# A change to a kernel

A Trainium2 kernel in raw Bass. Each change is traced through the code before it is run; then its result is given, and at the end why.

## The inputs

From the reference program:

~~~python
kernel_name = 'mk_adj_resnorm_d1_adj_256_2992c4'
_drawn_inputs = setup_inputs
def setup_inputs(seed: int = 0):
    np.random.seed(seed)
    _w = jnp.asarray
    def _rec_inputs():
        import jax
        import jax.numpy as jnp
        _gk = jax.random.key(seed)
        x = -0.000929 + 1 * jax.random.normal(jax.random.fold_in(_gk, 1), (8192, 256), jnp.float32)
        _a = jax.random.bernoulli(jax.random.fold_in(_gk, 2), 0.000976562, (8192, 8192))
        _a = jnp.logical_or(_a, jnp.swapaxes(_a, -1, -2))
        _a = jnp.logical_or(_a, jnp.eye(8192, dtype=bool))
        adj = _a.astype(jnp.int32)
        return x, adj
    x, adj = _rec_inputs()
    def _L0_gnn_setup():
        import jax, jax.numpy as jnp
        import numpy as np
        N = 4096
        IN_F = 256
        OUT_F = 64
        HEADS = 4
        NEG_SLOPE = 0.2
        key = jax.random.key(seed)
        k1, k2, k3, k4 = jax.random.split(key, 4)
        x = jax.random.normal(k1, (N, IN_F), dtype=jnp.float32)
        W = jax.random.normal(k2, (HEADS, IN_F, OUT_F), dtype=jnp.float32) * (1.0 / np.sqrt(IN_F))
        a = jax.random.normal(k3, (HEADS, 2 * OUT_F), dtype=jnp.float32) * (1.0 / np.sqrt(2 * OUT_F))
        adj_matrix = jax.random.randint(k4, (N, N), 0, 2, dtype=jnp.int32)
        return {'x': x, 'W': W, 'a': a, 'adj_matrix': adj_matrix}
    _L0_gnn_all = _L0_gnn_setup()
    _L0_gnn_in = {k: v for k, v in _L0_gnn_all.items() if k in ('W', 'a', )}
    del _L0_gnn_all
    return {
        "x": x,
        "adj": adj,
        "L0_gnn_W": _L0_gnn_in["W"],
        "L0_gnn_a": _L0_gnn_in["a"],
    }
def setup_inputs(seed=0):
    import zlib
    import numpy as np
    out = dict(_drawn_inputs(seed))
    spreads = {}
    factors = {}
    for name, (base, spread) in spreads.items():
        noise = np.random.default_rng([zlib.crc32(name.encode()), seed]).standard_normal(out[name].shape)
        drawn = base * np.exp(spread * noise) if base else spread * noise
        out[name] = jnp.asarray(drawn.astype(out[name].dtype))
    for name, factor in factors.items():
        out[name] = (out[name] * factor).astype(out[name].dtype)
    return out
~~~

## The kernel

This version passes the check below. Parts that the changes do not touch are left out, as marked.

~~~python
import concourse.bass as bass
from concourse import mybir
from contextlib import ExitStack
def gat_residual_norm(nc: bass.Bass, x: bass.AP, adj: bass.AP, W: bass.AP, a: bass.AP, out: bass.AP):
    fp32 = mybir.dt.float32
    fp16 = mybir.dt.float16
    fp8 = mybir.dt.float8e5
    fp8e4 = mybir.dt.float8e4
    u32 = mybir.dt.uint32
    i32 = mybir.dt.int32
    i8 = mybir.dt.int8
    u8 = mybir.dt.uint8
    ALU = mybir.AluOpType
    ACT = mybir.ActivationFunctionType
    AX = mybir.AxisListType
    RMAX = bass.bass_isa.ReduceOp.max
    P = 128
    N, F = x.shape
    H, _, O = W.shape
    B = 4
    T = 8
    CW = B * P
    RW = T * P
    NG = N // CW
    NC = N // RW
    NP = NC * H
    R = N // P
    KF = F // P
# ... lines 29 to 38 stand in the diff
    EPS = 1e-5
    LOW = 2.0 ** 14
    EDGE = (0x40404040, 0x04040404)
    assert N % RW == 0 and F == KF * P and H == 4 and H * O == F and NG % NB == 0
    ctx = ExitStack()
    with ctx:
        def sb(name, shape, dt):
            return ctx.enter_context(nc.sbuf_tensor(name, shape, dt))
        def sem(name):
            return ctx.enter_context(nc.semaphore(name))
        AT = sb("AT", [P, NG, B, 2, P], u32)
        raw = sb("raw", [P, 4, B, CW], i32)
        nat = sb("nat", [P, 2, CW, B], u8)
        d_all = sb("d_all", [P, R, H], fp32)
        ab = sb("ab", [P, R, H, 2], fp32)
        ident = sb("ident", [P, P], fp32)
        mx = sb("mx", [P, H], fp32)
# ... lines 56 to 65 left out
        big = sb("big", [P, 26224], fp32)
        def words(start, n):
            return big[:, start:start + n]
        sgn = words(0, 4096).bitcast(i8).rearrange("p (n b i) -> p n b i", n=NB, b=B)
        srow = words(4096, 2048).rearrange("p (n i) -> p n i", n=2)
        neg = words(6144, 4096).bitcast(fp8).rearrange("p (n b i) -> p n b i", n=NB, b=B)
        VR = 10240
        Vr = words(VR, 8320).bitcast(fp16)
        u = words(18560, 1040).rearrange("p (q v) -> p q v", v=VO)
        y = [words(start, 2048).rearrange("p (t f) -> p t f", t=T) for start in (19600, 21648)]
        XW = B * F
# ... lines 77 to 85 stand in the diff
        xg = [late[:, n * XW:(n + 1) * XW].rearrange("p (b f) -> p b f", b=B) for n in range(NX)]
        UW = B * H * VO
        U1, U2 = [[late[:, n * UW:(n + 1) * UW].rearrange("p (h b v) -> p h b v", b=B, h=H) for n in ns] for ns in ((0, 1), (2, 3))]
        acc = ctx.enter_context(nc.psum_tensor("acc", [P, 6, 512], fp32))
        tp = ctx.enter_context(nc.psum_tensor("tp", [P, 2, 512], fp32))
        s_dram = nc.dram_tensor("s_rows", [H, N], fp32, kind="Internal").ap()
        v_dram = nc.dram_tensor("v_parts", [H, NG, P, SV], fp16, kind="Internal").ap()
        w_in = sem("w_in")
        a_in = sem("a_in")
        x_in = [sem(f"x_in{n}") for n in range(NX)]
        ident_set = sem("ident_set")
        prod_done = sem("prod_done")
        wx_done = sem("wx_done")
        xTp_done = sem("xTp_done")
        xT_done = sem("xT_done")
        thin_done = sem("thin_done")
        sd_done = sem("sd_done")
        sdT_done = sem("sdT_done")
        s_kept = sem("s_kept")
        proj_done = sem("proj_done")
        mx_done = sem("mx_done")
# ... lines 107 to 112 left out
        s_out = [sem(f"s_out{n}") for n in range(NS)]
# ... lines 114 to 121 left out
        tp_done = sem("tp_done")
        at_done = sem("at_done")
# ... lines 124 to 138 left out
        added = sem("added")
# ... lines 140 to 150 left out
        adj_v = adj.rearrange("(c p t) (g w) -> c g p t w", p=P, t=B, w=CW)
        x_v = x.rearrange("(g b p) f -> g p b f", p=P, b=B)
        res_v = x.rearrange("(c t p) f -> c p t f", p=P, t=T)
        out_v = out.rearrange("(c t p) f -> c p t f", p=P, t=T)
        s_v = s_dram.rearrange("h (c w) -> h c w", w=RW)
# ... lines 156 to 158 left out
        dflat = d_all[:, :, :].rearrange("p r h -> p (r h)")
        pair = tp[:, :, :].rearrange("p n i -> p (n i)")
        def word(t, n):
            return t[:, n].rearrange("p b i -> p (b i)").bitcast(u32)
        def edges(g):
            return AT[:, g].rearrange("p b s i -> p (b s i)")
        def xt_of(n):
            return acc[:, 2 * n:2 * n + 2, :].rearrange("p k n -> p (k n)").rearrange("p (b h o) -> p h b o", b=B, h=H)
        def e_row(e, g):
            return e[:, g * B:(g + 1) * B, :].rearrange("p b h -> p h b")
        def e_of(e, g):
            return e_row(e, g).unsqueeze(3).broadcast_to([P, H, B, O])
# ... lines 171 to 175 left out
            q = t * 2 + cd
            return q // 3, (q % 3) * 2 * VO
        PIECES = ((0, 6), (6, 12), (12, 15), (15, 16))
        PART_OF_ROWS = (0, 0, 0, 1, 1, 1, 2, 2)
        def acc_piece(piece, part):
            q0, q1 = PIECES[piece]
            n = min(3, q1 - q0)
            v = acc[:, q0 // 3:(q1 + 2) // 3, 0:n * 2 * VO].rearrange("p k (s n) -> p k s n", s=n)
            return v[:, :, :, part * VO:(part + 1) * VO]
        def u_piece(piece):
# ... lines 186 to 204 stand in the diff
            return v_out[stage(g)], 16 * (g // 3 + 1)
# ... lines 206 to 217 stand in the diff
        def _(sp):
            for k in range(KF):
                sp.dma_start(Wx[:, k, 0:F].rearrange("p (h o) -> p h o", h=H),
                             W[:, k * P:(k + 1) * P, :].rearrange("h p o -> p h o")).then_inc(w_in, 16)
            sp.dma_start(aB, a.rearrange("(q h) n -> q h n", q=1).broadcast_to([P, H, 2 * O])).then_inc(a_in, 16)
            def load(c, u):
                sp.wait_ge(conv_done, c * UN + u + 1)
                sp.dma_start(raw[:, u % 4], adj_v[2 * c + u % 2, u // 2]).then_inc(raw_in[u % 4], 16)
            def load_x(g):
                sp.dma_start(xg[g % NX], x_v[g]).then_inc(x_in[g % NX], 16)
            def load_rows(c, h):
                sp.dma_start(srow[:, h % 2, :], s_v[h, c].partition_broadcast(P)).then_inc(row_in[h % 2], 16)
            def load_V(h, g):
# ... lines 231 to 243 stand in the diff
                sp.dma_start(v_dram[:, g].rearrange("h p v -> p h v"),
                             Vst[stage(g)].rearrange("p h b v -> p h (b v)")).then_inc(v_out[stage(g)], 16)
                for k in made_with(g):
                    load(0, k + 4)
                if g == 6:
                    for n in range(NS):
                        sp.wait_ge(s_out[n], 16 * NG // NS)
                    sp.wait_ge(proj_done, 6)
                    load_rows(0, 0)
                for q in range(NG):
# ... lines 254 to 261 left out
            def chunk(c, first=False, more=2):
                for h in range(H):
                    for g in range(NG):
                        s = h * NG + g
                        z = s - 2
                        if not (first and z < 0) and not (more == 0 and h == H - 1 and g >= 2):
                            sp.wait_ge(sums_done, 4 * NG * c + z + 5)
                            load_V((z // NG + 1) % H, z % NG)
                        if g == 3 and h < H - 1:
                            load_rows(c, h + 1)
                        if g == 3 and h == H - 1 and more:
                            load_rows(c + 1, 0)
                        for k in made_at(first, s):
                            ahead = (k + 4) // UN + 1
                            if ahead <= more:
                                load(c + ahead, (k + 4) % UN)
            chunk(0, first=True)
            with sp.Fori(1, NC - 2) as c:
                chunk(c)
            chunk(NC - 2, more=1)
            chunk(NC - 1, more=0)
        @block.gpsimd
        def _(pool):
            nc.gpsimd.memset(ident[:, :], 0.0).then_inc(ident_set, 1)
            pool.wait_ge(ident_set, 1)
            nc.gpsimd.affine_select(out=ident[:, :], in_=ident[:, :], compare_op=ALU.not_equal, fill=1.0,
                                    base=0, pattern=[[-1, P]], channel_multiplier=1).then_inc(ident_set, 1)
            nc.gpsimd.memset(half[:, :], -0.5).then_inc(ident_set, 1)
            pool.wait_ge(mx_done, 1)
            nc.gpsimd.partition_all_reduce(M[:, :], mx[:, :], P, RMAX).then_inc(M_done, 1)
            pool.wait_ge(scaled, 2)
            for g in range(NG):
                if g > 1:
                    pool.wait_ge(lo_done, g - 1)
                nc.gpsimd.tensor_copy(U1[g % 2][:, :, :, O], e_row(e1, g)).then_inc(ecol_done, 1)
                nc.gpsimd.tensor_copy(U2[g % 2][:, :, :, O], e_row(e2, g)).then_inc(ecol_done, 1)
            def load_res(c, n):
                pool.dma_start(y[n], res_v[c]).then_inc(res_in[n], 16)
            def deviation(c):
                pool.wait_ge(mv_done, c + 1)
                pool.sem_inc(pool_passed, 1)
                nc.gpsimd.tensor_scalar(rstd[:, :], mv[:, :, 1], EPS, None, ALU.add).then_inc(pow_done, 1)
                pool.wait_ge(pow_done, 2 * c + 1)
                nc.gpsimd.tensor_tensor(out=rstd[:, :], in0=rstd[:, :], in1=half[:, :], op=ALU.pow).then_inc(pow_done, 1)
                nc.gpsimd.tensor_scalar(shift[:, :], mv[:, :, 0], -1.0, None, ALU.mult).then_inc(shift_done, 1)
                pool.wait_ge(pow_done, 2 * c + 2)
                pool.wait_ge(shift_done, 2 * c + 1)
                nc.gpsimd.tensor_tensor(out=shift[:, :], in0=shift[:, :], in1=rstd[:, :], op=ALU.mult).then_inc(shift_done, 1)
# ... lines 310 to 319 left out
            def shares(p):
                w = ab[:, p // H * T:(p // H + 1) * T, p % H, :]
                pool.wait_ge(u_done, 3 * p + 6)
                nc.gpsimd.tensor_tensor(out=wden[:, :, :], in0=sums4()[:, :, :, O], in1=w, op=ALU.mult).then_inc(wden_done, 1)
                pool.wait_ge(wden_done, p + 1)
                nc.gpsimd.tensor_tensor(out=den[:, :], in0=wden[:, :, 0], in1=wden[:, :, 1], op=ALU.add).then_inc(den_done, 1)
                pool.wait_ge(rden_done, p + 1)
                nc.gpsimd.tensor_tensor(out=share[:, :, :], in0=w, in1=rden[:, :].unsqueeze(2).broadcast_to([P, T, 2]),
                                        op=ALU.mult).then_inc(share_done, 1)
            for c in range(NC):
                if c:
                    shares(c * H - 1)
                if c > 1:
                    store(c - 2, c % 2)
                    pool.wait_ge(out_done, 16 * (c - 1))
                    load_res(c, c % 2)
                shares(c * H)
                if c:
                    deviation(c - 1)
                shares(c * H + 1)
                shares(c * H + 2)
            store(NC - 2, (NC - 2) % 2)
            deviation(NC - 1)
            store(NC - 1, (NC - 1) % 2)
# ... lines 344 to 352 stand in the diff
                                     ACT.Copy).then_inc(at_done, 1)
            for g in range(NG):
# ... lines 355 to 367 stand in the diff
            nc.scalar.activation(e1, dM, ACT.Exp).then_inc(exp_done, 1)
            nc.scalar.activation(ab[:, :, :, 0], tN, ACT.Exp)
            nc.scalar.activation(ab[:, :, :, 1], tP, ACT.Exp).then_inc(ab_done, 1)
            def sign(g, h, b):
                r = (g * B + b) * H + h
                return nc.scalar.activation(sgn[:, g % NB, b, :], srow[:, h % 2, :], ACT.Sign,
                                            bias=dflat[:, r:r + 1], scale=-1.0)
            for g in range(NG):
                n = g % 2
                act.wait_ge(U_done, 2 * g + 2)
                act.wait_ge(ecol_done, 2 * g + 2)
                if g > 2:
                    act.wait_ge(*staged(g - 3))
# ... lines 381 to 387 stand in the diff
                    keep_first(k)
                if g in SIGNS_WITH:
                    z = SIGNS_WITH[g]
                    act.wait_ge(nd_done, 1)
                    act.wait_ge(proj_done, 4)
                    act.wait_ge(row_in[0], 16)
                    for b in range(scalar_blocks(z)):
                        ins = sign(z, 0, b)
                    ins.then_inc(sgn_done, 1)
            def low(p, part):
# ... lines 398 to 401 left out
                if isinstance(p, int) and p == 0 and part == 0:
                    act.wait_ge(*staged(NG - 2))
                if part == 0:
                    act.wait_ge(added, p + 1)
                for piece in ((0,), (1,), (2, 3))[part]:
                    ins = nc.scalar.activation(u_piece(piece), acc_piece(piece, 1), ACT.Copy, scale=1.0 / LOW)
                ins.then_inc(low_done, 1)
            def normalise(c, n, ts):
                if ts:
                    act.wait_ge(shift_done, 2 * c + 2)
# ... lines 412 to 437 stand in the diff
                chunk(2 * i, 0)
                chunk(2 * i + 1, 1)
            chunk(NC - 2, 0)
            chunk(NC - 1, 1, last=True)
            for part in range(3):
                low(NP - 1, part)
            normalise(NC - 1, (NC - 1) % 2, range(T))
        @block.vector
        def _(dve):
            dve.sem_inc(conv_done, 4)
            dve.sem_inc(sums_done, 4)
            dve.sem_inc(neg_done, 4)
            dve.sem_inc(u_done, 3)
            dve.sem_inc(added, 1)
            dve.sem_inc(at_done, 2)
# ... lines 453 to 463 stand in the diff
                nc.vector.tensor_reduce(Wx[:, :, F + n * H:F + (n + 1) * H], prod, AX.X, ALU.add).then_inc(wx_done, 1)
            def convert(k, u, plane):
                dve.wait_ge(raw_in[u % 4], 16 * (k // 4) + 16 if isinstance(k, int) else 4 * (k - u % 4) + 16)
                dve.wait_ge(tp_done, k + 1)
                dve.sem_inc(dve_passed, 1)
                to = nat[:, u % 2].rearrange("p (z w) t -> p z t w", z=2)
                of = raw[:, u % 4].rearrange("p t (z w) -> p z t w", z=2)
                if plane == 0:
# ... lines 472 to 501 stand in the diff
            nc.vector.tensor_tensor(out=tM, in0=s_all, in1=Mb, op=ALU.add).then_inc(exp_in, 1)
            dve.wait_ge(exp_in, 2)
            nc.vector.tensor_scalar(dflat, dflat, -1.0, None, ALU.mult).then_inc(nd_done, 1)
            nc.vector.tensor_scalar(tN, tM, 1.0 - SLOPE, 0.0, ALU.mult, ALU.min).then_inc(exp_in, 1)
            nc.vector.tensor_scalar(tP, tM, SLOPE - 1.0, 0.0, ALU.mult, ALU.min).then_inc(exp_in, 1)
            dve.wait_ge(exp_done, 2)
            nc.vector.tensor_scalar(e1, e1, LOW, None, ALU.mult).then_inc(scaled, 1)
            nc.vector.tensor_scalar(e2, e2, LOW, None, ALU.mult).then_inc(scaled, 1)
            dve.wait_ge(scaled, 2)
            def table(g):
# ... lines 512 to 515 left out
                nc.vector.tensor_tensor(out=U1[n][:, :, :, 0:O], in0=xt_of(n), in1=e_of(e1, g), op=ALU.mult).then_inc(U_done, 1)
                nc.vector.tensor_tensor(out=U2[n][:, :, :, 0:O], in0=xt_of(n), in1=e_of(e2, g), op=ALU.mult).then_inc(U_done, 1)
            def lows(g):
                n, z = g % 2, stage(g)
                dve.wait_ge(hi_done, 2 * g + 2)
                nc.vector.scalar_tensor_tensor(out=V_part(z, 1), in0=V_part(z, 0), scalar=-LOW, in1=rows_of(U1[n]),
                                               op0=ALU.mult, op1=ALU.add)
                nc.vector.scalar_tensor_tensor(out=V_part(z, 3), in0=V_part(z, 2), scalar=-LOW, in1=rows_of(U2[n]),
                                               op0=ALU.mult, op1=ALU.add).then_inc(lo_done, 1)
            for g in range(NG):
                table(g)
                if g:
                    lows(g - 1)
                for k in made_with(g):
                    convert(k, k, 0)
# ... lines 531 to 539 stand in the diff
                ins.then_inc(cmp_done, 1)
            def masks_of(n, g, plane, cmps, kept):
                dve.wait_ge(at_done, kept)
                dve.wait_ge(cmp_done, cmps)
                dve.wait_ge(sgn_done, n + 1)
                nc.vector.scalar_tensor_tensor(out=word(sgn, g % NB), in0=word(sgn, g % NB), scalar=EDGE[plane], in1=edges(g),
                                               op0=ALU.bitwise_and, op1=ALU.bitwise_and).then_inc(pos_done, 1)
            def rest_of(n, g, plane, kept):
                dve.wait_ge(at_done, kept)
                dve.wait_ge(sums_done, n + 1)
                dve.wait_ge(pos_done, n + 1)
                nc.vector.scalar_tensor_tensor(out=word(neg, g % NB), in0=edges(g), scalar=EDGE[plane], in1=word(sgn, g % NB),
                                               op0=ALU.bitwise_and, op1=ALU.bitwise_xor).then_inc(neg_done, 1)
            def high(p, part):
                dve.wait_ge(low_done, 3 * p + part + 1)
                for piece in ((0,), (1,), (2, 3))[part]:
                    ins = nc.vector.tensor_tensor(out=u_piece(piece), in0=u_piece(piece), in1=acc_piece(piece, 0), op=ALU.add)
                ins.then_inc(u_done, 1)
# ... lines 558 to 560 left out
            def weigh(p):
                dve.wait_ge(share_done, p + 1)
                u4 = sums4()[:, :, :, 0:O]
                nc.vector.tensor_tensor(out=u4, in0=u4, in1=share[:, :, :].unsqueeze(3).broadcast_to([P, T, 2, O]),
                                        op=ALU.mult).then_inc(wu_done, 1)
            def add_pos(p, ec, eh, n):
                dve.wait_ge(res_in[n], 8 * (ec - n) + 16)
                dve.wait_ge(wu_done, p + 1)
                yh = y[n][:, :, eh * O:(eh + 1) * O]
                nc.vector.tensor_tensor(out=yh, in0=yh, in1=sums4()[:, :, 0, 0:O], op=ALU.add).then_inc(half_added, 1)
            def add_neg(p, eh, n):
                dve.wait_ge(half_added, p + 1)
# ... lines 573 to 579 stand in the diff
                dve.wait_ge(stats_done, T * c + T)
                dve.sem_inc(dve_passed, 1)
# ... lines 582 to 588 stand in the diff
                    for g in range(NG):
                        s = h * NG + g
                        n = c * H * NG + s
# ... lines 592 to 608 stand in the diff
                            elif more:
                                convert(UN * (c + 1) + k, k, 1 - plane)
                        rest_of(n, g, plane, last[g])
                        if ended:
# ... lines 613 to 635 stand in the diff
            chunk(NC - 2, 0)
            chunk(NC - 1, 1, more=False)
            for part in range(3):
                high(NP - 1, part)
            w = ab[:, R - T:R, H - 1, :]
            dve.wait_ge(u_done, 3 * NP + 3)
            nc.vector.tensor_tensor(out=wden[:, :, :], in0=sums4()[:, :, :, O], in1=w, op=ALU.mult).then_inc(wden_done, 1)
            dve.wait_ge(wden_done, NP)
            nc.vector.tensor_tensor(out=den[:, :], in0=wden[:, :, 0], in1=wden[:, :, 1], op=ALU.add).then_inc(den_done, 1)
            inverse(NP - 1)
            dve.wait_ge(rden_done, NP)
# ... lines 647 to 649 left out
            add_pos(NP - 1, NC - 1, H - 1, 1)
            add_neg(NP - 1, H - 1, 1)
            moments(NC - 1, 1, range(T))
            spread(NC - 1)
        @block.tensor
        def _(pe):
            pe.wait_ge(ident_set, 3)
            def turn_x(g):
                n = g % 2
                pe.wait_ge(x_in[g % NX], 16 * (g // NX) + 16)
                if g > 1:
                    pe.wait_ge(xT_done, g - 1)
                for k in range(KF):
# ... lines 663 to 680 stand in the diff
                if g > 1:
                    pe.wait_ge(U_done, 2 * g - 2)
                for b in range(B):
                    for k in range(KF):
                        ins = nc.tensor.matmul(acc[:, 2 * n + b // 2, b % 2 * F:b % 2 * F + F], xT[g][:, k, b, :], Wx[:, k, 0:F],
                                               start=(k == 0), stop=(k == KF - 1))
                ins.then_inc(proj_done, 1)
            def turn_alone(k):
                pe.wait_ge(conv_done, k + 5)
                pe.wait_ge(at_done, k + 1)
                for b in range(B):
                    ins = nc.tensor.transpose(tp[:, k % 2, b * P:(b + 1) * P], natw[k % 2][:, b * P:(b + 1) * P], ident[:, :])
                ins.then_inc(tp_done, 1)
            def turn_masks(k, u):
                pe.wait_ge(conv_done, k + 5)
                pe.wait_ge(at_done, k + 2 - u % 2)
                for b in range(B):
# ... lines 698 to 714 stand in the diff
                if 0 < g < NG - 1:
                    project(g + 1)
                for k in made_with(g):
                    turn_alone(k)
            def sums(p, g):
                pe.wait_ge(pos_done, p * NG + g + 1)
                pe.wait_ge(v_in[g], 16 * p + 16)
                pe.sem_inc(pe_passed, 1)
                opened = set()
                def add(b, cd, t):
                    m = (pos, neg)[cd]
# ... lines 726 to 729 left out
                    return nc.tensor.matmul(acc[:, k, o:o + 2 * VO], m[:, g % NB, b, t * P:(t + 1) * P], Vr[:, v:v + 2 * VO],
                                            start=opens, stop=False, skip_group_check=True)
                if g in (0, NG - 1):
                    pe.wait_ge(neg_done, p * NG + g + 5)
                    pe.sem_inc(pe_passed, 1)
                    for t in range(T):
# ... lines 736 to 738 left out
                        for b in range(B):
                            for cd in range(2):
                                ins = add(b, cd, t)
                        if g == NG - 1 and t in (2, 5):
                            ins.then_inc(part_done, 1)
                else:
                    for cd in range(2):
# ... lines 746 to 748 left out
                        for b in range(B):
                            for t in range(T):
                                ins = add(b, cd, t)
                ins.then_inc(sums_done, 1)
            def one_pass(p, units):
                for g in range(NG):
                    for k, u in units(g):
                        turn_masks(k, u)
                    sums(p, g)
            for g in range(NG):
                for k in made_at(True, g):
# ... lines 760 to 768 stand in the diff
_OUTS = [((8192, 256), 'float32')]
def kernel(**inputs):
    import numpy as _np
    import concourse.bacc as _bacc
    from concourse import mybir as _mybir
    from concourse.bass_utils import run_bass_kernel_spmd as _run
    nc = _bacc.Bacc("TRN2", target_bir_lowering=False, num_devices=1)
    arrays, args = {}, []
    for name in _INS:
        a = _np.ascontiguousarray(inputs[name])
# ... lines 779 to 786 left out
~~~

## The check

Each version is built for the chip and then run in the instruction-level simulator with its race detector on. The run must end, and the outputs must be finite and agree with the reference within bounds. A version can fail by a data race, a semaphore race, a deadlock, NaN or inf, wrong values, a read of memory that it has not written, or a refusal by the build. The simulator fills memory that was never written with NaN and refuses most reads of bytes that still belong to an earlier tile. The race detector takes semaphore waits and drains, with what follows from them, as order. Queue order serves between TensorE's matmuls and transposes, except in the row-tile case below; on another engine it does not order a compute instruction's write after an earlier compute instruction's read, whatever the distance. It also counts as data races, when nothing orders them, two engines on one PSUM bank and 32-partition quadrant, reads included; two matmuls from different row tiles of one tiling mode into one bank and quadrant; and two Pool instructions in which different Q7 cores both read or both write the same 16 partitions, the cores being counted from each operand's start partition. A wait on an engine's compute instruction covers its earlier compute instructions. Most reads of SBUF or PSUM bytes last written under another tensor's name are refused, padding included.

## Change 1, to the kernel above

~~~diff
--- before.py
+++ after.py
@@ -29,10 +29,11 @@
     VO = O + 1
     HV = 4 * VO
     SV = B * HV
-    WX = F + 2 * H
+    WX = F + P // 4
+    NQ = NG // 4
     NB = 4
     NX = 4
-    NS = 4
+    NS = 2
     UN = 2 * NG
     HALF = NG // 2
     SLOPE = 0.2
@@ -77,9 +78,9 @@
         xT = [words(g * XW, XW).rearrange("p (k b q) -> p k b q", k=KF, b=B) for g in range(NG)]
         Vst = [words(start, 2080).bitcast(fp16).rearrange("p (h b v) -> p h b v", h=H, b=B) for start in (16384, 18464, 24144)]
         Wx = words(20544, KF * WX).rearrange("p (k n) -> p k n", k=KF)
-        aB = words(21072, H * 2 * O).rearrange("p (h n) -> p h n", h=H)
-        prod = words(21584, KF * F).rearrange("p (k h o) -> p k h o", k=KF, h=H)
-        sd = [words(24144 + n * CW, CW)[0:2 * H, :] for n in range(NS)]
+        aB = words(21120, H * 2 * O).rearrange("p (h n) -> p h n", h=H)
+        prod = words(21632, KF * F).rearrange("p (k h o) -> p k h o", k=KF, h=H)
+        sd = [words(24144 + n * CW, CW) for n in range(NS)]
         s_all, dM, tM, tN, tP, e2 = [words(22608 + n * R * H, R * H).rearrange("p (r h) -> p r h", h=H) for n in range(6)]
         e1 = dM
         late = AT[:, HALF:NG].rearrange("p g b s i -> p (g b s i)").bitcast(fp32)
@@ -186,19 +187,14 @@
             q0, q1 = PIECES[piece]
             n = min(3, q1 - q0)
             return u[:, q0:q1, :].rearrange("p (k s) v -> p k s v", s=n)
-        def scalar_blocks(g):
-            return B - g % 2
         def made_at(first, s):
             if not first:
                 return [s // 2] if s % 2 == 0 else []
             if s < NG:
                 return [k - UN for k in range(NG, UN) if (k - NG) * 4 // 5 == s]
             return [k for k in range(UN) if k * 3 // 2 == s - NG]
-        EARLY = 6
-        def made_early(g):
-            return [k for k in range(EARLY) if 2 * k + 4 == g]
         def made_with(g):
-            return [k for k in range(EARLY, NG) if -(-(k - EARLY) * 8 // 5) == g]
+            return [g]
         def stage(g):
             return (g + 2) % 3
         def staged(g):
@@ -206,12 +202,29 @@
         def last_x_under(q):
             return min(NG, -(-(VR + (q + 1) * SV // 2) // XW)) - 1
         SIGNS_WITH = {9: 0, 11: 1, 13: 2, 15: 3}
-        def kept_alone(first, s):
-            return made_at(True, s - 2) if first and 2 <= s < NG + 2 else []
-        def kept_pair(first, s):
+        def turned_at(first, s):
             if first:
-                return [(s - NG) // 3] if s >= NG and (s - NG) % 3 == 2 else []
-            return [s // 4] if s % 4 == 3 else []
+                return [k + i for k in made_at(True, s) for i in (-1, 0) if k % 2 == 1]
+            return [s // 2 - 1, s // 2] if s % 4 == 2 else []
+        def kept_at(first, after_first, s):
+            if first:
+                return [(s - NG) // 3 - 1] if s > NG and (s - NG) % 3 == 0 else [HALF * 2 - 1] if s == H * NG - 1 else []
+            if s == 1:
+                return [] if after_first else [-1]
+            return [(s - 5) // 4] if s % 4 == 1 else []
+        def scalar_blocks(g, last=False):
+            return B - g % 2 if not last else B if g == 0 else B - 1
+        def measured_at(s, last):
+            if last:
+                return [2 * (s - 12), 2 * (s - 12) + 1] if 12 <= s < NG else []
+            steps = (13, 15, NG + 3, NG + 5, NG + 13, NG + 15, 2 * NG + 3, 2 * NG + 5)
+            return [steps.index(s)] if s in steps else []
+        def normalised_at(s, last):
+            if last:
+                steps = (NG + 8, NG + 13, 2 * NG + 3, 2 * NG + 8, 2 * NG + 13, 3 * NG + 3, 3 * NG + 8, 3 * NG + 13)
+            else:
+                steps = (3 * NG + 3, 3 * NG + 7, 3 * NG + 11, 3 * NG + 15, 4 * NG + 3, 4 * NG + 7, 4 * NG + 11, 4 * NG + 15)
+            return [steps.index(s)] if s in steps else []
         def sums4():
             return u.rearrange("p (t c) v -> p t c v", c=2)
         @block.sync
@@ -231,13 +244,10 @@
                 sp.dma_start(Vr[:, g * SV:(g + 1) * SV], v_dram[h, g]).then_inc(v_in[g], 16)
             for g in range(NX):
                 load_x(g)
-            load(0, 0)
             for g in range(NX, NG):
                 sp.wait_ge(xTp_done, g - NX + 1)
                 load_x(g)
-                if g % 2 == 1:
-                    load(0, (g - 3) // 2)
-            for k in range(NG // 2 - 1, EARLY + 4):
+            for k in range(4):
                 load(0, k)
             for g in range(NG):
                 sp.wait_ge(lo_done, g + 1)
@@ -344,9 +354,11 @@
             pool.wait_ge(out_done, 16 * NC)
         @block.scalar
         def _(act):
-            def store_s(g):
-                act.wait_ge(sd_done, g + 1)
-                act.dma_start(s_dram[:, g * CW:(g + 1) * CW], sd[g % NS][0:H, :]).then_inc(s_out[g % NS], 16)
+            def store_s(q):
+                act.wait_ge(sd_done, q + 1)
+                for z in range(4):
+                    act.dma_start(s_dram[:, (4 * q + z) * CW:(4 * q + z + 1) * CW],
+                                  sd[q % NS][z * P // 4:z * P // 4 + H, :]).then_inc(s_out[q % NS], 16)
             def keep_first(k):
                 act.wait_ge(tp_done, k + 3)
                 nc.scalar.activation(AT[:, k // 2, :, k % 2, :].bitcast(fp32), tp[:, k % 2, :].rearrange("p (b i) -> p b i", b=B),
@@ -355,13 +367,9 @@
                 act.wait_ge(xTp_done, g + 1)
                 nc.scalar.activation(xT[g].rearrange("p k b q -> p (k b q)"),
                                      acc[:, g % 2 * 2:g % 2 * 2 + 2, :].rearrange("p k n -> p (k n)"), ACT.Copy).then_inc(xT_done, 1)
-                if g:
-                    store_s(g - 1)
-                for k in made_early(g - 2):
-                    keep_first(k)
-            store_s(NG - 1)
-            for k in made_early(NG - 2):
-                keep_first(k)
+                if g > 3 and g % 4 == 3:
+                    store_s(g // 4 - 1)
+            store_s(NQ - 1)
             act.wait_ge(exp_in, 4)
             nc.scalar.activation(e2, dM, ACT.Exp, scale=SLOPE).then_inc(exp_done, 1)
             act.wait_ge(exp_done, 1)
@@ -381,7 +389,7 @@
                 elif g == 0:
                     for z in range(NS):
                         act.wait_ge(s_out[z], 16 * NG // NS)
-                    act.wait_ge(sdT_done, NG)
+                    act.wait_ge(sdT_done, NQ)
                 nc.scalar.activation(V_part(stage(g), 0), rows_of(U1[n]), ACT.Copy, scale=1.0 / LOW).then_inc(hi_done, 1)
                 nc.scalar.activation(V_part(stage(g), 2), rows_of(U2[n]), ACT.Copy, scale=1.0 / LOW).then_inc(hi_done, 1)
                 for k in made_with(g):
@@ -412,26 +420,29 @@
                 for t in ts:
                     nc.scalar.activation(y[n][:, t, :], y[n][:, t, :], ACT.Identity, bias=shift[:, t:t + 1],
                                          scale=rstd[:, t:t + 1]).then_inc(norm_done, 1)
-            def normalised_at(h, g, last):
-                if last:
-                    return [h % 2 * 4 + g // 4] if h >= 2 and g % 4 == 3 else []
-                return [(h - 2) * 3 + g // 4 - 1] if h >= 2 and g in (5, 9, 13) else []
             def chunk(c, n, first=False, second=False, last=False):
                 for h in range(H):
                     p = c * H + h
                     act.wait_ge(row_in[h % 2], 32 * c + 16 * (h // 2 + 1))
                     for g in range(len(SIGNS_WITH) if first and h == 0 else 0, NG):
+                        if first and h == 0:
+                            for k in made_at(True, g - 4):
+                                keep_first(UN + k)
                         act.wait_ge(sums_done, p * NG + g + 1)
-                        for b in range(scalar_blocks(g)):
+                        for b in range(scalar_blocks(g, last)):
                             ins = sign(g, h, b)
-                            if b == scalar_blocks(g) - 1:
+                            if b == scalar_blocks(g, last) - 1:
                                 ins.then_inc(sgn_done, 1)
                             if g == 2 and b < 3 and not (first and h == 0):
                                 low(p - 1, b)
-                        if h == 0 and g in (5, 9) and not first and not second:
-                            normalise(c - 2, n, (6 + g // 8,))
+                        if not first and not second:
+                            normalise(c - 2, n, normalised_at(H * NG + h * NG + g, False))
                         if not first:
-                            normalise(c - 1, 1 - n, normalised_at(h, g, last))
+                            normalise(c - 1, 1 - n, normalised_at(h * NG + g, last))
+                    if first and h == 0:
+                        for z in range(NG - 4, NG):
+                            for k in made_at(True, z):
+                                keep_first(UN + k)
             chunk(0, 0, first=True)
             chunk(1, 1, second=True)
             with act.Fori(1, NC // 2 - 1) as i:
@@ -453,11 +464,12 @@
             dve.sem_inc(tp_done, 2)
             dve.wait_ge(w_in, 16 * KF)
             dve.wait_ge(a_in, 16)
+            nc.vector.memset(Wx[:, :, F + 2 * H:WX], 0.0).then_inc(wx_done, 1)
             wv = Wx[:, :, 0:F].rearrange("p k (h o) -> p k h o", h=H)
             for n in range(2):
                 for k in range(KF):
                     if n and k == 0:
-                        dve.wait_ge(wx_done, 1)
+                        dve.wait_ge(wx_done, 2)
                     nc.vector.tensor_tensor(out=prod[:, k], in0=wv[:, k], in1=aB[:, :, n * O:(n + 1) * O],
                                             op=ALU.mult).then_inc(prod_done, 1)
                 dve.wait_ge(prod_done, KF * (n + 1))
@@ -472,30 +484,30 @@
                     nc.vector.tensor_scalar(to.bitcast(fp8e4), of, 0.0, 1.0, ALU.is_gt, ALU.add, saturate=False).then_inc(conv_done, 1)
                 else:
                     nc.vector.tensor_scalar(to, of, 0.0, 59.0, ALU.is_gt, ALU.add).then_inc(conv_done, 1)
-            def keep(k):
-                dve.wait_ge(tp_done, k + 3)
-                nc.vector.tensor_scalar(AT[:, k // 2, :, k % 2, :], tp[:, k % 2, :].bitcast(u32).rearrange("p (b i) -> p b i", b=B),
-                                        EDGE[0], None, ALU.bitwise_and).then_inc(at_done, 1)
             def keep_pair(k, j, plane, n, g):
                 dve.wait_ge(tp_done, k + 4)
                 z = (g - j) % NG
                 dve.wait_ge(pos_done if z == 0 else neg_done, n + 1 if z == 0 else n - z + 5)
                 nc.vector.scalar_tensor_tensor(out=edges(j), in0=edges(j), scalar=EDGE[plane], in1=pair.bitcast(u32),
                                                op0=ALU.bitwise_and, op1=ALU.bitwise_or).then_inc(at_done, 2)
-            for g in range(NG):
-                dve.wait_ge(thin_done, g + 1)
-                if g >= NS:
-                    dve.wait_ge(s_out[g % NS], 16 * (g // NS))
-                    dve.wait_ge(sdT_done, g - NS + 1)
-                nc.vector.tensor_copy(sd[g % NS], acc[0:2 * H, 4, :]).then_inc(sd_done, 1)
-                for k in made_early(g):
-                    convert(k, k, 0)
-            thin = acc[:, 5, 0:R * 2 * H].rearrange("p (r w h) -> p r w h", w=2, h=H)
-            dve.wait_ge(sdT_done, NG)
-            nc.vector.tensor_reduce(mx[:, :], thin[:, :, 1, :].rearrange("p r h -> p h r"), AX.X, ALU.max).then_inc(mx_done, 1)
-            nc.vector.tensor_copy(s_all, thin[:, :, 0, :]).then_inc(s_kept, 1)
-            nc.vector.tensor_copy(d_all[:, :, :], thin[:, :, 1, :]).then_inc(s_kept, 1)
-            dve.wait_ge(s_kept, 2)
+            def by_nodes(q):
+                dve.wait_ge(sdT_done, q + 1)
+                of = acc[:, 5, :].rearrange("p (b z n) -> p z b n", b=B, z=4)
+                nc.vector.tensor_copy(s_all[:, q * 4 * B:(q + 1) * 4 * B, :].rearrange("p (z b) h -> p z b h", b=B),
+                                      of[:, :, :, 0:H]).then_inc(s_kept, 1)
+                nc.vector.tensor_copy(d_all[:, q * 4 * B:(q + 1) * 4 * B, :].rearrange("p (z b) h -> p z b h", b=B),
+                                      of[:, :, :, H:2 * H]).then_inc(s_kept, 1)
+            for q in range(NQ):
+                dve.wait_ge(thin_done, 4 * q + 4)
+                if q >= NS:
+                    dve.wait_ge(s_out[q % NS], 64 * (q // NS))
+                    dve.wait_ge(sdT_done, q - NS + 1)
+                nc.vector.tensor_copy(sd[q % NS], acc[:, 4, :]).then_inc(sd_done, 1)
+                if q:
+                    by_nodes(q - 1)
+            by_nodes(NQ - 1)
+            dve.wait_ge(s_kept, 2 * NQ)
+            nc.vector.tensor_reduce(mx[:, :], d_all[:, :, :].rearrange("p r h -> p h r"), AX.X, ALU.max).then_inc(mx_done, 1)
             dve.wait_ge(M_done, 1)
             Mb = M[:, :].unsqueeze(1).broadcast_to([P, R, H])
             nc.vector.tensor_tensor(out=dM, in0=d_all[:, :, :], in1=Mb, op=ALU.subtract).then_inc(exp_in, 1)
@@ -531,9 +543,9 @@
             lows(NG - 1)
             dve.wait_ge(row_in[0], 16)
             dve.wait_ge(at_done, NG + 2)
-            def compares(n, g, h):
+            def compares(n, g, h, blocks):
                 dve.wait_ge(sums_done, n + 1)
-                for b in range(scalar_blocks(g), B):
+                for b in range(blocks, B):
                     r = (g * B + b) * H + h
                     ins = nc.vector.tensor_scalar(sgnu[:, g % NB, b, :], srow[:, h % 2, :], dflat[:, r:r + 1], 255.0,
                                                   ALU.is_gt, ALU.mult)
@@ -573,7 +585,8 @@
                 yh = y[n][:, :, eh * O:(eh + 1) * O]
                 nc.vector.tensor_tensor(out=yh, in0=yh, in1=sums4()[:, :, 1, 0:O], op=ALU.add).then_inc(added, 1)
             def moments(c, n, ts):
-                dve.wait_ge(added, 4 * c + 5)
+                if ts:
+                    dve.wait_ge(added, 4 * c + 5)
                 for t in ts:
                     nc.vector.bn_stats(stats[:, t, :], y[n][:, t, :]).then_inc(stats_done, 1)
             def spread(c):
@@ -582,7 +595,7 @@
                 for t in range(T):
                     ins = nc.vector.bn_aggr(mv[:, t, :], stats[:, t, :])
                 ins.then_inc(mv_done, 1)
-            def chunk(c, plane, first=False, more=True):
+            def chunk(c, plane, first=False, after_first=False, more=True):
                 last = [UN * c + 2 * g + 4 for g in range(NG)]
                 for h in range(H):
                     dve.wait_ge(row_in[h % 2], 32 * c + 16 * (h // 2 + 1))
@@ -592,17 +605,18 @@
                         p = c * H + h - 1
                         ec, eh = (c - 1, H - 1) if h == 0 else (c, h - 1)
                         ended = not (first and h == 0)
-                        masks_of(n, g, plane, c * H * HALF + h * HALF + (g + 1) // 2, last[g])
+                        masks_of(n, g, plane, c * H * HALF + h * (HALF if more else NG - 1) + ((g + 1) // 2 if more else g), last[g])
                         if ended and g == 1:
                             high(p, 0)
                         if g < NG - 1:
-                            if scalar_blocks(g + 1) < B:
-                                compares(n + 1, g + 1, h)
-                        for k in kept_alone(first, s):
-                            keep(UN + k)
-                        for j in kept_pair(first, s) if more else []:
-                            keep_pair(UN * (c + 1) + 2 * j, j, plane, n, g)
-                            last[j] = UN * (c + 1) + 2 * j + 4
+                            if scalar_blocks(g + 1, not more) < B:
+                                compares(n + 1, g + 1, h, scalar_blocks(g + 1, not more))
+                        for j in kept_at(first, after_first, s):
+                            if j < 0:
+                                keep_pair(UN * (c + 1) + 2 * j, j + NG, 1 - plane, n, g)
+                            elif more:
+                                keep_pair(UN * (c + 1) + 2 * j, j, plane, n, g)
+                                last[j] = UN * (c + 1) + 2 * j + 4
                         for k in made_at(first, s):
                             if k < 0:
                                 convert(UN * (c + 1) + k, k + UN, plane)
@@ -613,23 +627,20 @@
                             if g == 1:
                                 high(p, 1)
                                 high(p, 2)
-                            if g == 3:
+                            if g == 5:
                                 inverse(p)
-                            if g == 4:
+                            if g == 7:
                                 weigh(p)
-                            if g == 6:
+                            if g == 9:
                                 add_pos(p, ec, eh, 1 - plane if h == 0 else plane)
-                            if g == 7:
+                            if g == 11:
                                 add_neg(p, eh, 1 - plane if h == 0 else plane)
                         if not first:
-                            if h == 0 and g in (9, 11, 13, 15):
-                                moments(c - 1, 1 - plane, (g // 2 - 4,))
-                            if h == 1 and g in (8, 10, 12, 14):
-                                moments(c - 1, 1 - plane, (g // 2,))
-                            if h == 1 and g == NG - 1:
+                            moments(c - 1, 1 - plane, measured_at(s, not more))
+                            if s == (NG + 2 if not more else 2 * NG + 13):
                                 spread(c - 1)
             chunk(0, 0, first=True)
-            chunk(1, 1)
+            chunk(1, 1, after_first=True)
             with dve.Fori(1, NC // 2 - 1) as i:
                 chunk(2 * i, 0)
                 chunk(2 * i + 1, 1)
@@ -663,18 +674,21 @@
                     for b in range(B):
                         ins = nc.tensor.transpose(acc[:, 2 * n + k, b * P:(b + 1) * P], xg[g % NX][:, b, k * P:(k + 1) * P], ident[:, :])
                 ins.then_inc(xTp_done, 1)
-            def thin(g):
-                pe.wait_ge(xT_done, g + 1)
-                pe.wait_ge(sd_done, g)
+            def thin(q):
+                pe.wait_ge(xT_done, 4 * q + 4)
+                pe.wait_ge(sd_done, q)
                 for k in range(KF):
-                    ins = nc.tensor.matmul(acc[0:2 * H, 4, :], Wx[:, k, F:WX], xT[g][:, k].rearrange("p b q -> p (b q)"),
-                                           start=(k == 0), stop=(k == KF - 1))
-                ins.then_inc(thin_done, 1)
-            def turn_sd(g):
-                pe.wait_ge(sd_done, g + 1)
+                    for z in range(4):
+                        ins = nc.tensor.matmul(acc[z * P // 4:(z + 1) * P // 4, 4, :], Wx[:, k, F:WX],
+                                               xT[4 * q + z][:, k].rearrange("p b q -> p (b q)"),
+                                               start=(k == 0), stop=(k == KF - 1))
+                        if k == KF - 1:
+                            ins.then_inc(thin_done, 1)
+            def turn_sd(q):
+                pe.wait_ge(sd_done, q + 1)
+                pe.wait_ge(s_kept, 2 * q)
                 for b in range(B):
-                    o = (g * B + b) * 2 * H
-                    ins = nc.tensor.transpose(acc[:, 5, o:o + 2 * H], sd[g % NS][:, b * P:(b + 1) * P], ident[0:2 * H, 0:2 * H])
+                    ins = nc.tensor.transpose(acc[:, 5, b * P:(b + 1) * P], sd[q % NS][:, b * P:(b + 1) * P], ident[:, :])
                 ins.then_inc(sdT_done, 1)
             def project(g):
                 n = g % 2
@@ -698,17 +712,16 @@
                     o = (2 * b + u % 2) * P
                     ins = nc.tensor.transpose(pair[:, o:o + P], natw[u % 2][:, b * P:(b + 1) * P], ident[:, :])
                 ins.then_inc(tp_done, 1)
-            turn_x(0)
-            pe.wait_ge(wx_done, 2)
             for g in range(NG):
-                if g < NG - 1:
-                    turn_x(g + 1)
-                thin(g)
-                if g:
-                    turn_sd(g - 1)
-                for k in made_early(g - 1):
-                    turn_alone(k)
-            turn_sd(NG - 1)
+                turn_x(g)
+                if g == 4:
+                    pe.wait_ge(wx_done, 3)
+                if g > 4 and g % 4 == 1:
+                    thin(g // 4 - 1)
+                if g > 4 and g % 4 == 3:
+                    turn_sd(g // 4 - 1)
+            thin(NQ - 1)
+            turn_sd(NQ - 1)
             project(0)
             project(1)
             for g in range(NG):
@@ -760,9 +773,9 @@
                     turn_alone(UN + k)
                 sums(0, g)
             for h in range(1, H):
-                one_pass(h, lambda g, h=h: [(UN + k, k) for k in made_at(True, h * NG + g)])
+                one_pass(h, lambda g, h=h: [(UN + k, k) for k in turned_at(True, h * NG + g)])
             for p in range(H, NP - H):
-                one_pass(p, lambda g: [((p + H) * HALF + g // 2, g // 2)] if g % 2 == 0 else [])
+                one_pass(p, lambda g: [((p + H) * HALF + k, k) for k in turned_at(False, g)])
             for p in range(NP - H, NP):
                 one_pass(p, lambda g: [])
 _INS = ['x', 'adj', 'L0_gnn_W', 'L0_gnn_a']
~~~

### Trace

**Step 1. Inventory.**
- Constants: WX 264→288, NQ=4, NS 4→2. With N=8192: NG=16, NC=8, H=4, UN=32, HALF=8, NP=32.
- `big` map: aB and prod move, and sd takes 128 partitions.
- Schedules: `made_early` and EARLY go, and `made_with(g)` becomes `[g]`. New are `turned_at`, `kept_at`, `scalar_blocks(g, last)`, `measured_at` and `normalised_at`.
- sync: the early raw loads become four.
- scalar: `store_s` per quad (sd, s_out), fewer early keeps, `keep_first(UN+k)` in chunk 0 (tp, AT, at_done), new normalise steps.
- vector: memset of the Wx padding (wx_done), `by_nodes` (bank 5, s_kept), `keep` removed, new compare counts (cmp_done), later keep_pair. inverse, weigh, add_pos and add_neg move to g = 5, 7, 9, 11, and moments and spread get new steps.
- tensor: `thin` in four column strips of bank 4, `turn_sd` 128 wide into bank 5, pairs turned together.
- gpsimd: no hunk.

**Step 2. Space.** Wx takes 20544..21120, aB 21120..21632 and prod 21632..22144, all below s_all at 22608. sd takes 24144..25168, inside the 26224 words. No two that live together overlap.

**Step 3. Wx.** The memset brings wx_done to 1 and the reduces bring it to 2 and 3. The second product round waits for 2, and PE waits for 3 at g=4, before thin(0) at g=5. The padding is written before it is read.

**Step 4. thin, turn_sd, by_nodes.** thin(q) needs xT_done 4q+4 and sd_done q, and it raises thin_done by 4. Each z starts its own quadrant of bank 4, and the Trainium skill (PSUM page) makes groups in different quadrants independent.
- Trips: DVE copies sd[0] at thin_done 4. PE at g=7 runs turn_sd(0). DVE q=1 copies, then by_nodes(0) gives s_kept 2. turn_sd(1) at g=11 waits for that 2.
- q=2 waits for s_out[0] ≥ 64 (store_s(0) at act g=7) and sdT_done 1. turn_sd(2) needs s_kept 4, which by_nodes(1) gives after the q=2 copy. thin(3) and turn_sd(3) then follow with s_kept 6.
- Could bank 5 be rewritten while it is read? `pe.wait_ge(s_kept, 2 * q)` closes that.
- Layout: column z·32+n of block b goes to row 16q+4z+b, which matches g·B+b.
- Each s_out reaches 2·64=128, equal to 16·NG//NS. Vst[2] is written only after both s_out waits and sdT_done 4.

**Step 5. Act's keeps in chunk 0.** Do the unmasked copies matter? Plane 0 bytes are 0x38 or 0x40 and plane 1 bytes 0x3B or 0x3C. Each EDGE mask is zero on the other plane's bytes, and every use applies an EDGE mask, so the values agree.
- AT[8..15] lies over U1 and U2. keep_first(16) waits for tp_done 19, from turn_alone(16), which waits for conv_done 21. That convert follows lows(15) on DVE, so the last reads of U are covered.
- Progress: k=16,17 are kept at act g=4, k=29 at g=14, and k=31 after the loop through z=12. masks_of(15) needs at_done 34, and act's g=15 needs only sums(11), so this moves.
- Can act and DVE increments of at_done mix? turn_masks(32) waits for at_done 34, and keep_pair(32) needs tp_done 36, so all of act's increments come first.

**Step 6. Pairs.** In chunk 0 pair j is turned at s=17+3j and kept at 19+3j; j=15 is turned at 62 and kept at 63. In later chunks it is turned at 4j+2 and kept at 4j+5, with j=15 kept at s=1 of the next chunk by k=UN(c+1)-2. There z=(1-15)%16=2 gives neg_done ≥ n+3, which is rest_of(n-2), the right last reader. Chunk 1 skips s=1 by `after_first`. The next turn waits for at_done k+2, so the bank pair is free.

**Step 7. Last-chunk compares.** Act does 4 blocks at g=0 and 3 otherwise. DVE compares for g=1..15, which is 15 per pass. The wait 7·32 + 15h + g matches. `low` needs b=0,1,2 at g=2, and three blocks are there.

**Step 8. Statistics against the Pool order.** measured_at puts t=0..7 at s=13, 15, 19, 21, 29, 31, 35, 37. added reaches 4c+1 at s=11, so the moments can run. The wait on added also covers the earlier bn_aggr reads of stats. spread(c-1) is now at s = 2·NG+13 = 45, where it used to be h=1, g=15 (s=31). Who waits for mv_done, and what does that engine hold back?

Pool, unchanged, runs per c: shares(cH); `if c: deviation(c - 1)`; shares(cH+1); shares(cH+2). deviation(c-1) begins with `pool.wait_ge(mv_done, c)`.

Chunk 1 by hand:
- h=0, p=3: Pool's shares(3) serves it. At h=1, p=4: inverse at s=21 and weigh at s=23 are served by shares(4).
- Pool then enters deviation(0) and waits for mv_done ≥ 1. The only printed increment is bn_aggr's `.then_inc(mv_done, 1)` in spread(0), at DVE s=45.
- h=2, p=5: DVE reaches `inverse(5)` at s=37; its body is left out. At the latest, at s=39, `weigh(5)` runs `dve.wait_ge(share_done, 6)`.
- share_done grows by one per Pool shares(p). shares(0..4) gives 5, and the sixth comes from shares(5), behind deviation(0) in Pool's stream.

So DVE at s ≤ 39 waits for Pool, and Pool waits for DVE at s=45.

**Step 9. Is there an escape?** The printed initial sem_incs are conv_done, sums_done, neg_done, u_done, added, at_done and tp_done. Neither share_done nor mv_done is among them. A wait in Pool's stream holds everything behind it, so shares(5) cannot overtake. At the old s=31 spread came before s=36, where weigh(5) stood, so the old order closed.

**Step 10. Remaining places.** In the last chunk spread is at s=18, before weigh at s=39, so that chunk would not form the cycle. Normalise from s=51 comes after 45 and is consistent by itself. DVE stalls in chunk 1, so neither is reached. The later keep_pair steps add no cycle of their own.

**Step 11. Weighing.** Startup, keeps, pairs and compare counts close by their waits. The cycle mv_done → deviation(0) → shares(5) → share_done 6 → weigh(5) → spread(0) holds on every schedule and is first met in chunk 1. The forecast is a hang, with no earlier race found in the printed lines.

Verdict before the run: it deadlocks (chance of passing: 3 in 100).

### Result

The version deadlocked.

~~~text
DeadlockException: Deadlock detected!
simulate(): machine quiescent with 19 timeline(s) still parked — deadlock:
  core 0 I-1377: parked on SemWait { wait: SyncWait { sync_type: semaphore, id: 175, ant_name: Some("mv_done"), wait_mode: sem_ge_imm, wait_value: Some(1), wait_reg: None }, receive_overhead_ns: 8 }
  core 0 I-18171: parked on SemWait { wait: SyncWait { sync_type: semaphore, id: 152, ant_name: Some("conv_done"), wait_mode: sem_ge_imm, wait_value: Some(88), wait_reg: None }, receive_overhead_ns: 12 }
  core 0 I-2379: parked on SemWait { wait: SyncWait { sync_type: semaphore, id: 161, ant_name: Some("sums_done"), wait_mode: sem_ge_imm, wait_value: Some(107), wait_reg: None }, receive_overhead_ns: 8 }
[cut]
~~~

## Trying a fix

Step 8 found this fault. I-1377 waits for `mv_done` 1: Pool in `deviation(0)`. PE's `conv_done` 88 is the s=38 convert, so the vector queue stands before it. Pool must run `shares(cH+1)` first, except in the last chunk, whose normalise starts at s=24.

~~~diff
--- before.py
+++ after.py
@@ -345,7 +345,9 @@
                     load_res(c, c % 2)
                 shares(c * H)
-                if c:
+                if c == NC - 1:
                     deviation(c - 1)
                 shares(c * H + 1)
+                if 0 < c < NC - 1:
+                    deviation(c - 1)
                 shares(c * H + 2)
             store(NC - 2, (NC - 2) % 2)
~~~

Pool now serves `weigh` at s=39, then `deviation` after s=45, before s=53 needs `shares(cH+2)`; normalise at s=51 finds `shift_done`. The last chunk keeps spread 18, shares 21, normalise 24. Counts stay, and the next `bn_aggr` remains behind a later `share_done`. The wait of `store` for the previous normalise, in left-out lines, and later chunks not yet simulated are the risk; the order otherwise closes, so a pass is likely. Chance of passing: 83 in 100.

The patched version passed the check.

The run confirms that the new place of `deviation` breaks the cycle in the middle chunks, and that the last chunk runs with the old place; the patched version was not run on a chip. The patch cures the fault and keeps the later `spread`. It costs the middle chunks no earlier `deviation`, since `spread` at s=45 already rules one out. "Pool must run `shares(cH+1)` first" is too strong: moving `moments` and `spread` ahead of `inverse` would also do, but would undo that part of the change.

## Why change 1 failed

The rule comes from the code: a wait holds all later instructions of its stream, so what the awaited engine needs first may not be queued behind it. Before the change `spread` closed pass h=1, ahead of the next pass's `inverse` and `weigh`; that order alone protected Pool's early `deviation`. A chip would hang too (not run); the Trainium skill's page on hangs names unsatisfiable waits as a cause.

The trace in hindsight. The forecast of the trace was right, with the right cause. Step 8 decided it by setting `deviation(0)` ahead of `shares(5)`, and step 9 excluded an initial increment. The result narrows the open doubt in step 8: the stop came before the convert at s=38, so likely at `inverse(5)`, whose body is left out; s=39 was given only as the latest point. The failing run got through startup and chunk 0 without a report, which fits steps 3 to 6. It did not reach the keep at s=1 of step 6, step 7 or the last-chunk part of step 10; the patched version ran through all three and passed.

To carry over. When a producing step such as `spread` is moved later in one engine's schedule, find the engine that waits for it and check that nothing queued behind that wait is needed by the first engine before the new step, in middle and last chunks separately.
